# A change to a kernel

A Trainium2 kernel in Tile for eight cores. Each change is traced through the code before it is run; then its result is given, and at the end why.

## The inputs

From the reference program:

~~~python
kernel_name = 'mk_prb_d1_jaxref_r4_9699ae'
_drawn_inputs = setup_float32
def setup_float32(seed: int=0):
    np.random.seed(seed)
    _w = jnp.asarray
    def _L0_attn_setup():
        import jax, jax.numpy as jnp
        import numpy as np
        N_HEADS = 16
        D_MODEL = 256
        SEQ_LEN = 512
        BATCH = 4
        key = jax.random.key(0)
        k1, k2, k3 = jax.random.split(key, 3)
        std = 1.0 / np.sqrt(D_MODEL)
        x = jax.random.normal(k1, (BATCH, SEQ_LEN, D_MODEL), dtype=jnp.float32)
        w_qkv = std * jax.random.normal(k2, (D_MODEL, 3 * D_MODEL), dtype=jnp.float32)
        w_o = std * jax.random.normal(k3, (D_MODEL, D_MODEL), dtype=jnp.float32)
        return {'x': x, 'w_qkv': w_qkv, 'w_o': w_o}
    _L0_attn_in = _L0_attn_setup()
    def _L0_ffn_setup():
        import jax, jax.numpy as jnp
        import numpy as np
        EPS = 1e-09
        key = jax.random.key(0)
        k1, k2, k3, k4 = jax.random.split(key, 4)
        B, T, H, D, E = (2, 512, 256, 256, 8)
        x = jax.random.normal(k1, (B, T, H), dtype=jnp.float32)
        gate_w = jax.random.normal(k2, (E, H), dtype=jnp.float32) * 0.02
        gate_up_proj = jax.random.normal(k3, (E, H, 2 * D), dtype=jnp.float32) * 0.02
        down_proj = jax.random.normal(k4, (E, D, H), dtype=jnp.float32) * 0.02
        return {'x': x, 'gate_w': gate_w, 'gate_up_proj': gate_up_proj, 'down_proj': down_proj}
    _L0_ffn_in = _L0_ffn_setup()
    _d = {'L0_attn_x': _L0_attn_in['x'], 'L0_attn_w_qkv': _L0_attn_in['w_qkv'], 'L0_attn_w_o': _L0_attn_in['w_o'], 'L0_ffn_gate_w': _L0_ffn_in['gate_w'], 'L0_ffn_gate_up_proj': _L0_ffn_in['gate_up_proj'], 'L0_ffn_down_proj': _L0_ffn_in['down_proj']}
    _x0 = _d['L0_attn_x']
    _d['L0_attn_x'] = jax.random.normal(jax.random.fold_in(jax.random.key(0), 1), (4, 2048, 256), dtype=_x0.dtype)
    del _x0
    return _d
def setup_float32(seed=0):
    import zlib
    import numpy as np
    out = dict(_drawn_inputs(seed))
    spreads = {}
    factors = {'L0_ffn_gate_w': 5.39, 'L0_ffn_gate_up_proj': 4.695, 'L0_ffn_down_proj': 4.7}
    for name, (base, spread) in spreads.items():
        noise = np.random.default_rng([zlib.crc32(name.encode()), seed]).standard_normal(out[name].shape)
        drawn = base * np.exp(spread * noise) if base else spread * noise
        out[name] = jnp.asarray(drawn.astype(out[name].dtype))
    for name, factor in factors.items():
        out[name] = (out[name] * factor).astype(out[name].dtype)
    return out
def setup_inputs():
    return {k: jnp.asarray(v).astype(jnp.bfloat16) for k, v in setup_float32(0).items()}
~~~

## The kernel

This version passes the check below.

~~~python
import contextlib
import concourse.bass as bass
import concourse.tile as tile
from concourse import mybir
F32 = mybir.dt.float32
BF = mybir.dt.bfloat16
AF = mybir.ActivationFunctionType
OP = mybir.AluOpType
AX = mybir.AxisListType
T = 2048
D = 256
NT = 16
OWN = 1024
E = 8
GROUPS = [list(range(8))]
CHUNKS = [(128, 128), (256, 256), (768, 256), (512, 256), (0, 128)]
NS = 23
BIG = 3.0e38
SAFE = (60.0 / 16) ** 4
def input_shard_spec():
    return {"L0_attn_x": (("core_a", "core_b"), None, None)}
def chunk_steps(c0, n):
    tiles = []
    for j in range(NT):
        q0 = max(c0, 64 * j)
        if c0 + n > q0:
            tiles.append((j, q0, c0 + n - q0))
    if c0 == 0:
        steps = []
        for g2 in range(2):
            off, cur = 0, []
            for g in (2 * g2, 2 * g2 + 1):
                for (j, q0, w) in tiles:
                    cur.append((g, j, q0, w, off))
                    off += w
            steps.append(dict(c0=c0, n=n, items=cur, used=off, late=[], ends=[2 * g2, 2 * g2 + 1]))
        return steps
    shared = tiles[-2] if n == 256 else None
    bins, cur, off = [], [], 0
    for (j, q0, w) in [t for t in tiles if t is not shared]:
        if off + w > 512:
            bins.append((cur, off))
            cur, off = [], 0
        cur.append((j, q0, w, off))
        off += w
    bins.append((cur, off))
    bins = bins[:1] + bins[-1:] + bins[1:-1] if len(bins) > 2 else bins
    steps = []
    for g in range(4):
        for bi, (items, used) in enumerate(bins):
            last = bi == len(bins) - 1
            steps.append(dict(c0=c0, n=n, items=[(g, *it) for it in items], used=used, late=[], ends=[]))
        if shared and g == 0:
            j, q0, w = shared
            steps.append(dict(c0=c0, n=n, items=[(k, j, q0, w, 128 * k) for k in range(4)], used=512, late=[], ends=[], shared=True))
        if shared:
            j, q0, w = shared
            steps[-1]["late"] = [(g, j, q0, w, 128 * g)]
        steps[-1]["ends"] = [g]
    return steps
def kernel(tc, ins, outs):
    nc = tc.nc
    x, wqkv, wo = ins["L0_attn_x"], ins["L0_attn_w_qkv"], ins["L0_attn_w_o"]
    gw, wgu, wdn = ins["L0_ffn_gate_w"], ins["L0_ffn_gate_up_proj"], ins["L0_ffn_down_proj"]
    out = outs[0]
    ET = mybir.EngineType
    I32, U32 = mybir.dt.int32, mybir.dt.uint32
    RV, G, A, T_ = nc.vector, nc.gpsimd, nc.scalar, nc.tensor
    chain = []
    class Dripping:
        def __getattr__(self, name):
            f = getattr(RV, name)
            def call(*a, **k):
                r = f(*a, **k)
                for _ in range(2):
                    if chain:
                        chain.pop(0)()
                return r
            return call
    V = Dripping()
    pid = nc.partition_id()
    h = pid % 2
    with (
        tc.sbuf_pool(name="const", bufs=1) as cst,
        tc.sbuf_pool(name="work", bufs=2) as wk,
        tc.sbuf_pool(name="probs", bufs=3) as pp,
        tc.psum_pool(name="ring", bufs=3) as ring,
        tc.psum_pool(name="one", bufs=1) as one,
        tc.psum_pool(name="acc", bufs=1) as acc,
        tc.manual_schedule(engines={ET.PE, ET.Activation, ET.DVE, ET.Pool, ET.SP}),
        contextlib.ExitStack() as early_stack,
    ):
        early = early_stack.enter_context(tc.sbuf_pool(name="early", bufs=1))
        late = []
        X = early.tile([128, NT, D], BF, name="X")
        W = cst.tile([128, 2, 3 * D], BF, name="W")
        XO = cst.tile([128, 8, D], BF, name="XO")
        GW = cst.tile([8, D], BF, name="GW")
        WO = cst.tile([128, 2, D], BF, name="WO")
        WG = cst.tile([128, E, 2, 2 * D], BF, name="WG")
        WD = cst.tile([128, E, 2, D], BF, name="WD")
        xv = x[:, :, :].rearrange("o (j p two) d -> two p (o j) d", p=64, two=2)
        xo_src = x[:, :, :].rearrange("o (t p two) d -> two p (o t) d", p=128, two=2)
        wv = wqkv[:, :].rearrange("(c p) n -> p c n", p=128)
        for jc in range(4):
            for e in range(2):
                (nc.sync, nc.scalar)[e].dma_start(out=X[64 * e:64 * e + 64, 4 * jc:4 * jc + 4, :], in_=xv[e][:, 4 * jc:4 * jc + 4, :])
            if jc == 0:
                nc.sync.dma_start(out=W[:, 0, :], in_=wv[:, 0, :])
                nc.scalar.dma_start(out=W[:, 1, :], in_=wv[:, 1, :])
        nc.sync.dma_start(out=GW[:], in_=gw[:, :])
        nc.sync.dma_start(out=XO[:], in_=xo_src[bass.ds(h, 1)].rearrange("o p t d -> (o p) t d"))
        Wk = cst.tile([128, 2, 16, 32], BF, name="Wk")
        Wq = cst.tile([128, 2, 16, 32], BF, name="Wq")
        Va = cst.tile([128, NT, 16, 32], BF, name="Va")
        ones = cst.tile([128, 128], F32, name="ones")
        identf = cst.tile([128, 128], F32, name="identf")
        ident = cst.tile([128, 128], BF, name="ident")
        upper = cst.tile([128, 128], BF, name="upper")
        onesb = cst.tile([128, 128], BF, name="onesb")
        bm = cst.tile([128, 128], F32, name="bm")
        mhalf = cst.tile([128, 8], F32, name="mhalf")
        rowone = cst.tile([128, 1], F32, name="rowone")
        mask = cst.tile([128, 64], BF, name="mask")
        mwide = cst.tile([128, 65], F32, name="mwide")
        big = cst.tile([128, 65], F32, name="big")
        zt = cst.tile([128, D], BF, name="zt")
        tw = cst.tile([128, 8, E], F32, name="tw")
        thr = cst.tile([1, NS], F32, name="thr")
        junk = cst.tile([128, 512], BF, name="junk")
        V.memset(junk[:], 0.0)
        warm = cst.tile([1, 1], F32, name="warm")
        V.memset(warm[:], 0.0)
        A.activation(warm[:], warm[:], AF.Exp)
        G.memset(ones[:], 1.0)
        G.affine_select(out=identf[:], in_=ones[:], pattern=[[-1, 128]], compare_op=OP.is_equal, fill=0.0, base=0, channel_multiplier=1)
        G.memset(mhalf[:], -0.5)
        V.memset(Wq[:, :, :, 16:32], 0.0)
        V.memset(Wk[:, :, :, 16:32], 0.0)
        V.tensor_copy(ident[:], identf[:])
        V.reduce_sum(rowone[:], identf[:].rearrange("p (a b) -> p a b", b=32)[:, :, 16], axis=AX.X)
        V.memset(Va[:, 0:8, :, 16:32], 0.0)
        Wv = W[:].rearrange("p c (h n) -> p c h n", n=48)
        def consts():
            G.memset(big[:], BIG)
            for e in range(2):
                G.affine_select(out=mwide[64 * e:64 * e + 64, :], in_=big[64 * e:64 * e + 64, :], pattern=[[1, 65]], compare_op=OP.is_ge, fill=0.0, base=-1, channel_multiplier=-1)
            G.tensor_copy(mask[0:64, :], mwide[0:64, 1:65])
            G.tensor_copy(mask[64:128, :], mwide[64:128, bass.ds(h, 64)])
            G.memset(zt[:], 0.0)
            nc.sync.dma_start(out=xg[:, :].rearrange("(i p) d -> p i d", p=128), in_=zt[:].unsqueeze(1).broadcast_to([128, NS, D]))
        def consts2():
            G.memset(onesb[:], 1.0)
            G.affine_select(out=upper[:], in_=onesb[:], pattern=[[1, 128]], compare_op=OP.is_gt, fill=0.0, base=0, channel_multiplier=-1)
            for e in range(E):
                G.memset(tw[:, :, e:e + 1], float(E - e))
            for i in range(NS):
                G.memset(thr[:, i:i + 1], 128.0 * i)
            G.memset(bm[:], 0.0)
            for i in range(4):
                G.memset(bm[32 * i:32 * i + 32, 32 * i:32 * i + 32], 1.0)
        xg = nc.dram_tensor("xg_slots", [NS * 128, D], BF, kind="Internal")
        yg = nc.dram_tensor("yg_slots", [NS * 128, D], BF, kind="Internal")
        def weights():
            nc.sync.dma_start(out=WO[:], in_=wo[:, :].rearrange("(c p) n -> p c n", p=128))
            for e2 in range(4):
                for e in (2 * e2, 2 * e2 + 1):
                    nc.sync.dma_start(out=WG[:, e], in_=wgu[e].rearrange("(c p) n -> p c n", p=128))
                nc.sync.dma_start(out=WD[:, 2 * e2:2 * e2 + 2], in_=wdn[2 * e2:2 * e2 + 2].rearrange("e (c p) n -> p e c n", p=128))
        st = cst.tile([128, NT, 6], F32, name="st")
        mv = cst.tile([128, NT, 2], F32, name="mv")
        rstd = cst.tile([128, NT], F32, name="rstd")
        nmr = cst.tile([128, NT], F32, name="nmr")
        XT = cst.tile([128, 2, T], BF, name="XT")
        xs = XT[:].rearrange("p c (j e q) -> p c j e q", e=2, q=64)
        def stats(js):
            for j in js:
                V.bn_stats(st[:, j, :], X[:, j, :])
            for j in js:
                V.bn_aggr(mv[:, j, :], st[:, j, :])
        def rst(q):
            qq = slice(4 * q, 4 * q + 4)
            V.tensor_scalar(rstd[:, qq], mv[:, qq, 1], 1e-5, None, op0=OP.add)
            G.tensor_tensor(rstd[:, qq], rstd[:, qq], mhalf[:, 0:4], op=OP.pow)
        XNs = {}
        def apply(q, engs):
            qq = slice(4 * q, 4 * q + 4)
            XN = XNs[q] = early.tile([128, 4, D], BF, name=f"XN{q % 2}")
            if "act" in engs:
                V.scalar_tensor_tensor(nmr[:, qq], mv[:, qq, 0], -1.0, rstd[:, qq], op0=OP.mult, op1=OP.mult)
            for k in range(4):
                j = 4 * q + k
                if engs[k] == "act":
                    A.activation(XN[:, k, :], X[:, j, :], AF.Identity, bias=nmr[:, j:j + 1], scale=rstd[:, j:j + 1])
                else:
                    eng = V if engs[k] == "dve" else G
                    eng.tensor_scalar(XN[:, k, :], X[:, j, :], mv[:, j, 0:1], rstd[:, j:j + 1], op0=OP.subtract, op1=OP.mult)
        def transp(q, engs=("dve",)):
            pt = one.tile([128, 2, 512], BF, name="M")
            for k in range(4):
                for c in range(2):
                    T_.transpose(pt[:, c, 128 * k:128 * k + 128], XNs[q][:, k, 128 * c:128 * c + 128], ident[:])
            if engs == ("act",):
                A.copy(XT[:, :, 512 * q:512 * q + 512], pt[:])
            else:
                V.tensor_copy(XT[:, :, 512 * q:512 * q + 512], pt[:])
        def transp2(q):
            for c in range(2):
                pt = ring.tile([128, 2, 512], BF, name="S")
                for k in range(4):
                    T_.transpose(pt[:, 0, 128 * k:128 * k + 128], XNs[q][:, k, 128 * c:128 * c + 128], ident[:])
                if c:
                    A.copy(XT[:, c, 512 * q:512 * q + 512], pt[:, 0, :])
                else:
                    V.tensor_copy(XT[:, c, 512 * q:512 * q + 512], pt[:, 0, :])
        def warm_pe(n):
            pt = ring.tile([128, 2, 512], F32, name="S")
            for _ in range(n):
                T_.matmul(pt[:, 0, :], junk[:, 0:128], junk[:], start=True, stop=True)
        KTa = cst.tile([128, 4, T], BF, name="KT")
        QTa = cst.tile([128, 4, OWN], BF, name="QT")
        KT = [KTa[:, g, :] for g in range(4)]
        QT = [QTa[:, g, :] for g in range(4)]
        def kq(g, q, eng="dve", split=False):
            ps = ring.tile([128, 2, 512], F32, name="S")
            pq = one.tile([128, 256], F32, name="M") if split else ps[:, 1, 0:256]
            for c in range(2):
                T_.matmul(ps[:, 0, :], Wk[:, c, 4 * g:4 * g + 4, :].rearrange("p a b -> p (a b)"),
                          XT[:, c, 512 * q:512 * q + 512], start=(c == 0), stop=(c == 1))
            for c in range(2):
                T_.matmul(pq[:, 0:256].rearrange("p (j q) -> p j q", q=64), Wq[:, c, 4 * g:4 * g + 4, :].rearrange("p a b -> p (a b)"),
                          xs[:, c, 4 * q:4 * q + 4, bass.ds(h, 1), :].rearrange("p j o q -> p j (o q)"), start=(c == 0), stop=(c == 1))
            if eng == "act":
                A.activation(KT[g][:, 512 * q:512 * q + 512], ps[:, 0, :], AF.Identity, bias=rowone[:])
            else:
                V.tensor_scalar(KT[g][:, 512 * q:512 * q + 512], ps[:, 0, :], rowone[:], None, op0=OP.add)
            if eng == "act" and not split:
                A.copy(QT[g][:, 256 * q:256 * q + 256], pq[:, 0:256])
            else:
                V.tensor_copy(QT[g][:, 256 * q:256 * q + 256], pq[:, 0:256])
        def proj_v(q, eng="dve"):
            ps = ring.tile([128, 4, D], F32, name="S")
            for k in range(4):
                for c in range(2):
                    T_.matmul(ps[:, k, :].rearrange("p (h n) -> p h n", n=16), XT[:, c, 128 * (4 * q + k):128 * (4 * q + k) + 128], Wv[:, c, :, 32:48], start=(c == 0), stop=(c == 1))
            o = Va[:, 4 * q:4 * q + 4, :, 0:16]
            i_ = ps[:].rearrange("p k (h n) -> p k h n", n=16)
            if eng == "act":
                A.copy(o, i_)
            else:
                V.tensor_copy(o, i_)
        flag = cst.tile([1, 1], I32, name="flag")
        gram = {}
        done = set()
        def grams(which):
            w = (Wq, Wk)[which]
            ps = one.tile([128, 4, 128], F32, name="M")
            for g in range(4):
                for c in range(2):
                    wg = w[:, c, 4 * g:4 * g + 4, :].rearrange("p a b -> p (a b)")
                    T_.matmul(ps[:, g, :], wg, wg, start=(c == 0), stop=(c == 1))
            gram[which] = early.tile([128, 4, 128], BF, name=f"gram{which}")
            V.tensor_tensor(gram[which][:], ps[:], bm[:].unsqueeze(1).broadcast_to([128, 4, 128]), op=OP.mult)
        def bound(part):
            if part == 0:
                ps = one.tile([128, 4, 128], F32, name="M")
                for g in range(4):
                    T_.matmul(ps[:, g, :], gram[0][:, g, :], gram[1][:, g, :], start=True, stop=True)
                gram[2] = early.tile([128, 4, 128], BF, name="gram2")
                gram[3] = early.tile([128, 4], F32, name="gram3")
                for g in range(4):
                    A.activation(gram[2][:, g, :], ps[:, g, :], AF.Square, accum_out=gram[3][:, g:g + 1])
            elif part == 1:
                ps = one.tile([128, 4], F32, name="M")
                T_.matmul(ps[:], bm[:], gram[3][:], start=True, stop=True)
                V.tensor_scalar(gram[3][:], ps[:], SAFE, None, op0=OP.is_le)
            else:
                ps = one.tile([128, 4], F32, name="M")
                T_.matmul(ps[:], ones[:], gram[3][:], start=True, stop=True)
                fl = wk.tile([1, 1], F32, name="fl")
                V.reduce_sum(fl[:], ps[0:1, :], axis=AX.X)
                V.tensor_scalar(flag[:], fl[:], 511.5, None, op0=OP.is_lt)
        GWT = cst.tile([128, 2, E], BF, name="GWT")
        XOT = early.tile([128, 2, OWN], BF, name="XOT")
        XNO = early.tile([128, 8, D], BF, name="XNO")
        so = cst.tile([128, 8, 6], F32, name="so")
        mo = cst.tile([128, 8, 2], F32, name="mo")
        ro = cst.tile([128, 8], F32, name="ro")
        sh = [128, 8, E]
        L, ta, ex, sel1, sel2 = (cst.tile(sh, F32, name=f"rt{i}") for i in range(5))
        lg = cst.tile([128, 9, E], F32, name="lg")
        s1 = cst.tile([128, 8], F32, name="s1")
        s2 = cst.tile([128, 8], F32, name="s2")
        w12 = cst.tile([128, 2, 8], F32, name="w12")
        idx = cst.tile([128, 2, 8], U32, name="idx")
        selb = cst.tile(sh, BF, name="selb")
        cum = cst.tile([128, 9, E], F32, name="cum")
        off = cst.tile([128, E + 1], F32, name="off")
        cnt = cst.tile([128, E], I32, name="cnt")
        cmp = cst.tile([1, NS, E], F32, name="cmp")
        texf = cst.tile([1, NS], F32, name="texf")
        tex = cst.tile([1, NS], I32, name="tex")
        tt = V.tensor_tensor
        rt_ = RV.tensor_tensor
        pc = cst.tile([128, 2, 64], F32, name="pc")
        bc = lambda a: a.unsqueeze(2).broadcast_to(sh)
        sd = nc.dram_tensor("own_st", [2, 64, NT, 3], F32, kind="Internal")
        xd = nc.dram_tensor("own_xn", [2, 64, NT, D], BF, kind="Internal")
        def own_stats():
            nc.sync.dma_start(out=sd[:, :, :, 0:2].rearrange("e p t s -> (e p) t s"), in_=mv[:])
            nc.sync.dma_start(out=sd[:, :, :, 2].rearrange("e p t -> (e p) t"), in_=rstd[:])
            for e in range(2):
                v = sd[bass.ds(h, 1)].rearrange("o p (t two) s -> two (o p) t s", two=2)[e]
                nc.sync.dma_start(out=mo[64 * e:64 * e + 64, :, :], in_=v[:, :, 0:2])
                nc.sync.dma_start(out=ro[64 * e:64 * e + 64, :], in_=v[:, :, 2])
        def own_rows(q):
            nc.sync.dma_start(out=xd[:, :, 4 * q:4 * q + 4, :].rearrange("e p t d -> (e p) t d"), in_=XNs[q][:])
            for e in range(2):
                nc.sync.dma_start(out=XNO[64 * e:64 * e + 64, 2 * q:2 * q + 2, :], in_=xd[bass.ds(h, 1), :, 4 * q:4 * q + 4, :].rearrange("o p (t two) d -> two (o p) t d", two=2)[e])
        def router_t(t2):
            if t2 == 0:
                pg = one.tile([128, 2, E], BF, name="M")
                for c in range(2):
                    T_.transpose(pg[:, c, :], GW[:, 128 * c:128 * c + 128], ident[0:8, 0:8])
                V.tensor_copy(GWT[:], pg[:])
            pt = one.tile([128, 2, 512], BF, name="M")
            for c in range(2):
                for k in range(4):
                    T_.transpose(pt[:, c, 128 * k:128 * k + 128], XO[:, 4 * t2 + k, 128 * c:128 * c + 128], ident[:])
            V.tensor_copy(XOT[:, :, 512 * t2:512 * t2 + 512], pt[:])
        def router_logits():
            pl = one.tile([128, 9, E], F32, name="M")
            for c in range(2):
                T_.matmul(pl[:, 8, :], onesb[:], GWT[:, c, :], start=(c == 0), stop=(c == 1))
            for t in range(8):
                for c in range(2):
                    T_.matmul(pl[:, t, :], XOT[:, c, 128 * t:128 * t + 128], GWT[:, c, :], start=(c == 0), stop=(c == 1))
            RV.tensor_copy(lg[:], pl[:])
            C = lambda f, *a, **k: chain.append(lambda: f(*a, **k))
            C(rt_, ta[:], lg[:, 8:9, :].broadcast_to(sh), mo[:, :, 0:1].broadcast_to(sh), op=OP.mult)
            C(rt_, L[:], lg[:, 0:8, :], ta[:], op=OP.subtract)
            C(rt_, L[:], L[:], bc(ro[:]), op=OP.mult)
            C(RV.tensor_reduce, out=s1[:], in_=L[:], axis=AX.X, op=OP.max)
            C(rt_, ex[:], L[:], bc(s1[:]), op=OP.subtract)
            for k in range(2):
                sk = (sel1, sel2)[k]
                if k:
                    C(RV.scalar_tensor_tensor, L[:], sel1[:], -3e38, L[:], op0=OP.mult, op1=OP.add)
                    C(RV.tensor_reduce, out=s1[:], in_=L[:], axis=AX.X, op=OP.max)
                C(rt_, ta[:], L[:], bc(s1[:]), op=OP.is_equal)
                C(rt_, ta[:], ta[:], tw[:], op=OP.mult)
                C(RV.tensor_reduce, out=s1[:], in_=ta[:], axis=AX.X, op=OP.max)
                C(rt_, sk[:], ta[:], bc(s1[:]), op=OP.is_equal)
            C(rt_, selb[:], sel1[:], sel2[:], op=OP.add)
            C(done.add, "rlc")
        def router_slots():
            pl = one.tile([128, 2, 64], F32, name="M")
            sb = selb[:].rearrange("p t e -> p (t e)")
            T_.matmul(pl[:, 0, :], upper[:], sb, start=True, stop=True)
            T_.matmul(pl[:, 1, :], onesb[:], sb, start=True, stop=True)
            RV.tensor_copy(pc[:], pl[:])
            C = lambda f, *a, **k: chain.append(lambda: f(*a, **k))
            tot = pc[:, 1, :].rearrange("p (t e) -> p t e", e=E)
            RV.memset(cum[:, 0, :], 0.0)
            RV.memset(off[:], 0.0)
            for t in range(8):
                C(rt_, cum[:, t + 1, :], cum[:, t, :], tot[:, t, :], op=OP.add)
            C(RV.tensor_scalar, cnt[:], cum[:, 8, :], 127.0, None, op0=OP.add)
            C(RV.tensor_scalar, cnt[:], cnt[:], -128, None, op0=OP.bitwise_and)
            C(RV.tensor_copy, off[:, 1:E + 1], cnt[:])
            for e in range(1, E):
                C(rt_, off[:, e + 1:e + 2], off[:, e:e + 1], off[:, e + 1:e + 2], op=OP.add)
            C(rt_, ta[:], pc[:, 0, :].rearrange("p (t e) -> p t e", e=E), cum[:, 0:8, :], op=OP.add)
            C(rt_, ta[:], ta[:], off[:, 0:E].unsqueeze(1).broadcast_to(sh), op=OP.add)
            for k in range(2):
                C(rt_, L[:], ta[:], (sel1, sel2)[k][:], op=OP.mult)
                C(RV.tensor_reduce, out=s1[:], in_=L[:], axis=AX.X, op=OP.add)
                C(RV.tensor_copy, idx[:, k, :], s1[:])
            C(done.add, "rslc")
            C(rt_, cmp[:], thr[:].unsqueeze(2).broadcast_to([1, NS, E]), off[0:1, 1:E + 1].unsqueeze(1).broadcast_to([1, NS, E]), op=OP.is_ge)
            C(RV.tensor_reduce, out=texf[:], in_=cmp[:], axis=AX.X, op=OP.add)
            C(RV.tensor_scalar, tex[:], texf[:], 7.0, None, op0=OP.min)
            C(done.add, "tex")
        scat = []
        def scatter(t, k):
            i = G.indirect_dma_start(out=xg[:, :], out_offset=bass.IndirectOffsetOnAxis(ap=idx[:, k, t:t + 1], axis=0), in_=XNO[:, t, :], in_offset=None)
            for p in scat:
                tc.declare_no_dep(i.ins, p.ins.name, reason="slots are unique")
            scat.append(i)
        def router_weights():
            C = lambda f, *a, **k: chain.append(lambda: f(*a, **k))
            A.activation(ex[:], ex[:], AF.Exp)
            C(RV.reduce_sum, s2[:], ex[:], axis=AX.X)
            C(RV.reciprocal, s2[:], s2[:])
            C(rt_, ex[:], ex[:], bc(s2[:]), op=OP.mult)
            C(rt_, ta[:], ex[:], selb[:], op=OP.mult)
            for k in range(2):
                C(RV.reduce_sum, s2[:], ta[:], axis=AX.X)
                C(RV.tensor_scalar, s2[:], s2[:], 1e-9, None, op0=OP.add)
                C(RV.reciprocal, s2[:], s2[:])
                C(rt_, ta[:], ta[:], bc(s2[:]), op=OP.mult)
            for k in range(2):
                C(rt_, L[:], ta[:], (sel1, sel2)[k][:], op=OP.mult)
                C(RV.tensor_reduce, out=s1[:], in_=L[:], axis=AX.X, op=OP.add)
                C(RV.tensor_scalar, w12[:, k, :], s1[:], 0.5, None, op0=OP.mult)
            C(done.add, "rwc")
        FA = cst.tile([128, 8, D], F32, name="FA")
        Ys = []
        xgt, hts = {}, {}
        xgs = {}
        def xg_load(b):
            n = min(4, NS - 4 * b)
            xgs[b] = wk.tile([128, 4, D], BF, name="xgs")
            i = nc.sync.dma_start(out=xgs[b][:, 0:n, :], in_=xg[512 * b:512 * b + 128 * n, :].rearrange("(i p) d -> p i d", p=128))
            for p in scat:
                tc.add_manual_dep(i.ins, p.ins.name, mybir.DependencyInfo(mybir.DependencyClass.Sync, mybir.DependencyReason.DATA), reason="slots written")
        def moe_t(b):
            n = min(4, NS - 4 * b)
            pt = one.tile([128, 2, 512], BF, name="M")
            for k in range(n):
                for c in range(2):
                    T_.transpose(pt[:, c, 128 * k:128 * k + 128], xgs[b][:, k, 128 * c:128 * c + 128], ident[:])
            xgt[b] = wk.tile([128, 2, 512], BF, name="xgt")
            V.tensor_copy(xgt[b][:, :, 0:128 * n], pt[:, :, 0:128 * n])
            hts[b] = wk.tile([128, 4, 2, 128], BF, name="ht")
        tev = {}
        def moe_up(i):
            b, k = i // 4, i % 4
            tev[i] = nc.values_load(tex[0:1, i:i + 1], engines={ET.PE}, min_val=0, max_val=E - 1, skip_runtime_bounds_check_because="a count clamped to 7 by the min above")
            ps = one.tile([128, 4, 128], F32, name="M")
            for gu in range(2):
                for m in range(2):
                    for c in range(2):
                        T_.matmul(ps[:, 2 * gu + m, :], WG[:, bass.ds(tev[i], 1), c, 256 * gu + 128 * m:256 * gu + 128 * m + 128].rearrange("p o n -> p (o n)"),
                                  xgt[b][:, c, 128 * k:128 * k + 128], start=(c == 0), stop=(c == 1))
            gu_ = gus[i] = wk.tile([128, 4, 128], BF, name="gu")
            V.tensor_copy(gu_[:], ps[:])
        gus = {}
        def moe_act(i):
            b, k = i // 4, i % 4
            th = wk.tile([128, 2, 128], BF, name="th")
            A.activation(th[:], gus[i][:, 0:2, :], AF.Tanh, scale=0.5)
            ga = wk.tile([128, 2, 128], BF, name="ga")
            V.scalar_tensor_tensor(ga[:], th[:], 1.0, gus[i][:, 0:2, :], op0=OP.add, op1=OP.mult)
            V.tensor_tensor(hts[b][:, k, :, :], ga[:], gus[i][:, 2:4, :], op=OP.mult)
        def moe_down(b):
            n = min(4, NS - 4 * b)
            ps = ring.tile([128, 4, D], F32, name="S")
            for k in range(n):
                for m in range(2):
                    T_.matmul(ps[:, k, :], hts[b][:, k, m, :], WD[:, bass.ds(tev[4 * b + k], 1), m, :].rearrange("p o n -> p (o n)"), start=(m == 0), stop=(m == 1))
            ys = wk.tile([128, 4, D], BF, name="ys")
            V.tensor_copy(ys[:, 0:n, :], ps[:, 0:n, :])
            nc.sync.dma_start(out=yg[512 * b:512 * b + 128 * n, :].rearrange("(i p) d -> p i d", p=128), in_=ys[:, 0:n, :])
        def pick(t, k):
            G.indirect_dma_start(out=Ys[0][:, k, t, :], in_=yg[:, :], in_offset=bass.IndirectOffsetOnAxis(ap=idx[:, k, t:t + 1], axis=0), out_offset=None)
        early_post = (1, 2, 3)
        def combine(t):
            base = FA[:, t, :] if t in early_post else XO[:, t, :]
            V.scalar_tensor_tensor(FA[:, t, :], Ys[0][:, 0, t, :], w12[:, 0, t:t + 1], base, op0=OP.mult, op1=OP.add)
            o = OB[:, t, :] if t in early_post else FA[:, t, :]
            V.scalar_tensor_tensor(o, Ys[0][:, 1, t, :], w12[:, 1, t:t + 1], FA[:, t, :], op0=OP.mult, op1=OP.add)
        def scores(step):
            tiles = []
            for hp in range(2):
                s = ring.tile([128, 2, 512], F32, name="S")
                for (g, j, q0, w, o) in step["items"]:
                    for i in (2 * hp, 2 * hp + 1):
                        T_.matmul(s[:, i % 2, o:o + w], KT[g][32 * i:32 * i + 32, 128 * j:128 * j + 128],
                                  QT[g][32 * i:32 * i + 32, q0:q0 + w], start=True, stop=True, tile_position=(32 * i, 0))
                tiles.append(s)
            return tiles
        def expo(s, p, hp, used):
            A.activation(p[:, 2 * hp:2 * hp + 2, 0:used], s[:, :, 0:used], AF.Exp, scale=0.0625)
        def masks(step, p):
            for (g, j, q0, w, o) in step["items"]:
                if q0 == 64 * j:
                    V.tensor_tensor(p[:, :, o:o + 64], p[:, :, o:o + 64], mask[:].unsqueeze(1).broadcast_to([128, 4, 64]), op=OP.min)
        O = acc.tile([128, 2, 256], F32, name="O")
        OU = cst.tile([128, 4, OWN], BF, name="OU")
        OB = cst.tile([128, 8, D], BF, name="OB")
        PM = {}
        def values(step, p):
            c0, n = step["c0"], step["n"]
            todo = [(p, it) for it in step["items"]]
            if "shared" in step:
                PM[0] = p
                todo = []
            todo += [(PM[0], it) for it in step["late"]]
            for x_, (pt, (g, j, q0, w, o)) in enumerate(todo):
                stop = g in step["ends"] and (x_ == len(todo) - 1 or todo[x_ + 1][1][0] != g)
                for i in range(4):
                    T_.matmul(O[32 * i:32 * i + 32, g % 2, q0 - c0:q0 - c0 + w], Va[:, j, 4 * g + i, :], pt[:, i, o:o + w],
                              start=(j == 0), stop=stop, tile_position=(0, 32 * i), skip_group_check=True)
            for g in step["ends"]:
                V.tensor_copy(OU[:, g, c0:c0 + n], O[:, g % 2, 0:n])
        pst = {}
        def post(t, part, tail=False):
            pool, nm = (ring, "S") if tail else (one, "M")
            if part == 0:
                po = pool.tile([128, 16, 32], BF, name=nm)
                for g in range(4):
                    T_.transpose(po[:, 4 * g:4 * g + 4, :].rearrange("p a b -> p (a b)"), OU[:, g, 128 * t:128 * t + 128], ident[:])
                rc = wk.tile([128, 16, 1], F32, name="rc")
                V.reciprocal(rc[:], po[:, :, 16:17])
                an = wk.tile([128, 16, 16], BF, name="an")
                tt(an[:], po[:, :, 0:16], rc[:].broadcast_to([128, 16, 16]), op=OP.mult)
                pst[t] = an
            elif part == 1:
                pt = pool.tile([128, 2, 128], BF, name=nm)
                av = pst[t][:].rearrange("p a b -> p (a b)")
                for c in range(2):
                    T_.transpose(pt[:, c, :], av[:, 128 * c:128 * c + 128], ident[:])
                at = wk.tile([128, 2, 128], BF, name="at")
                if tail:
                    A.copy(at[:], pt[:])
                else:
                    V.tensor_copy(at[:], pt[:])
                pst[t] = at
            else:
                pw = pool.tile([128, D], F32, name=nm)
                for c in range(2):
                    T_.matmul(pw[:], pst[t][:, c, :], WO[:, c, :], start=(c == 0), stop=(c == 1))
                if t in early_post:
                    tt(FA[:, t, :], pw[:], XO[:, t, :], op=OP.add)
                else:
                    tt(OB[:, t, :], pw[:], FA[:, t, :], op=OP.add)
        def gather(t0, nt):
            ev = late[0].tile([128, 8, nt * D], BF, name=f"ev{t0}")
            with tc.collective(replica_groups=GROUPS, shared_outs=[ev[:]], sems=1) as cc:
                (recv,) = cc.sems
                inc = cc.remote_dma_broadcast_einops(ev[:], OB[:, t0:t0 + nt, :].rearrange("p t d -> p (t d)"), remote_sem=recv, repeat="R p f -> S p R f")
                cc.wait_inc(recv, inc, acquire=[ev[:]])
            ov = out[:, :, :].rearrange("b (t p two) d -> b two p t d", p=128, two=2)
            for r in range(8):
                (nc.sync if r % 2 == 0 else nc.scalar if t0 == 0 else nc.sync).dma_start(out=ov[r // 2][r % 2][:, t0:t0 + nt, :], in_=ev[:, r, :].rearrange("p (t d) -> p t d", d=D))
        KS = early.tile([128, T], BF, name="KS")
        QS = early.tile([128, 512], BF, name="QS")
        VS = early.tile([128, 4, 32], BF, name="VS")
        def row_maxima():
            kb = early.tile([128, 1922], BF, name="kb")
            G.memset(kb[:], 0.0)
            G.affine_select(out=kb[:], in_=kb[:], pattern=[[-1, 1922]], compare_op=OP.is_ge, fill=-BIG, base=896, channel_multiplier=1)
            with tc.For_i(0, 8, 1) as t:
                with tc.For_i(0, 4, 1) as g:
                    RV.tensor_copy(KS[:], KTa[:, bass.ds(g, 1), :].rearrange("p o n -> p (o n)"))
                    RV.tensor_copy(QS[:, 0:128], QTa[:, bass.ds(g, 1), bass.ds(t * 128, 128)].rearrange("p o n -> p (o n)"))
                    mx = wk.tile([128, 4, 5], F32, name="mx")
                    mt = wk.tile([128, 4, 32], BF, name="mt")
                    RV.memset(mt[:], 0.0)
                    for i in range(4):
                        rows = slice(32 * i, 32 * i + 32)
                        for b in range(4):
                            ps = one.tile([128, 512], F32, name="M")
                            T_.matmul(ps[:], QS[rows, 0:128], KS[rows, 512 * b:512 * b + 512], start=True, stop=True, tile_position=(32 * i, 0))
                            pv = ps[:].rearrange("p (j e q) -> p j e q", e=2, q=64)
                            for e in range(2):
                                u0 = 896 + 256 * b - t * 128
                                if e:
                                    u0 = u0 + 1 - h
                                RV.tensor_tensor(pv[:, :, e, :], pv[:, :, e, :], kb[:, bass.ds(u0, 256)].rearrange("p (j q) -> p j q", q=64), op=OP.add)
                            RV.tensor_reduce(out=mx[:, i, b:b + 1], in_=ps[:], axis=AX.X, op=OP.max)
                    RV.tensor_reduce(out=mx[:, :, 4], in_=mx[:, :, 0:4], axis=AX.X, op=OP.max)
                    RV.tensor_scalar(mt[:, :, 16], mx[:, :, 4], -1.0, None, op0=OP.mult)
                    pt = one.tile([128, 128], BF, name="M")
                    T_.transpose(pt[:], mt[:].rearrange("p a b -> p (a b)"), ident[:])
                    qv = QTa[:, bass.ds(g, 1), bass.ds(t * 128, 128)].rearrange("p o n -> p (o n)")
                    RV.tensor_tensor(qv, qv, pt[:], op=OP.add)
        def redo():
            wd = early.tile([128, 833], BF, name="wd")
            mw = early.tile([128, 832], BF, name="mw")
            acc_ = early.tile([128, 384], F32, name="acc_")
            G.memset(wd[:], BIG)
            for e in range(2):
                G.affine_select(out=wd[64 * e:64 * e + 64, :], in_=wd[64 * e:64 * e + 64, :], pattern=[[1, 833]], compare_op=OP.is_ge, fill=0.0, base=-321, channel_multiplier=-1)
            G.tensor_copy(mw[0:64, :], wd[0:64, 1:833])
            G.tensor_copy(mw[64:128, :], wd[64:128, bass.ds(h, 832)])
            Of = O[:].rearrange("p a b -> p (a b)")[:, 0:384]
            with tc.For_i(0, 4, 1) as g:
                RV.memset(acc_[:], 0.0)
                RV.tensor_copy(QS[:], QTa[:, bass.ds(g, 1), 0:512].rearrange("p o n -> p (o n)"))
                with tc.For_i(0, 8, 1) as j:
                    RV.tensor_copy(KS[:, 0:128], KTa[:, bass.ds(g, 1), bass.ds(j * 128, 128)].rearrange("p o n -> p (o n)"))
                    RV.tensor_copy(VS[:], Va[:, bass.ds(j, 1), bass.ds(g * 4, 4), :].rearrange("p o i n -> p (o i) n"))
                    p = pp.tile([128, 4, 512], BF, name="P")
                    for hp in range(2):
                        sc = ring.tile([128, 2, 512], F32, name="S")
                        for i in (2 * hp, 2 * hp + 1):
                            T_.matmul(sc[:, i % 2, 0:384], KS[32 * i:32 * i + 32, 0:128], QS[32 * i:32 * i + 32, 128:512], start=True, stop=True, tile_position=(32 * i, 0))
                        A.activation(p[:, 2 * hp:2 * hp + 2, 0:384], sc[:, :, 0:384], AF.Exp, scale=0.0625)
                    for i in range(4):
                        RV.tensor_tensor(p[:, i, 0:384], p[:, i, 0:384], mw[:, bass.ds(448 - j * 64, 384)], op=OP.min)
                    for i in range(4):
                        T_.matmul(Of[32 * i:32 * i + 32, :], VS[:, i, :], p[:, i, 0:384], start=True, stop=True, tile_position=(0, 32 * i), skip_group_check=True)
                    RV.tensor_tensor(acc_[:], acc_[:], Of, op=OP.add)
                RV.tensor_copy(OU[:, bass.ds(g, 1), 128:512].rearrange("p o n -> p (o n)"), acc_[:])
        steps = []
        for (c0, n) in CHUNKS:
            steps += chunk_steps(c0, n)
        ns = len(steps)
        GUARD = sum(1 for s in steps if s["c0"] in (128, 256))
        A.copy(Wk[:, 0, :, 0:16], Wv[:, 0, :, 16:32])
        A.copy(Wq[:, 0, :, 0:16], Wv[:, 0, :, 0:16])
        A.copy(Wk[:, 1, :, 0:16], Wv[:, 1, :, 16:32])
        A.copy(Wq[:, 1, :, 0:16], Wv[:, 1, :, 0:16])
        stats(range(4))
        rst(0)
        stats(range(4, 6))
        warm_pe(9)
        apply(0, ("dve", "act", "dve", "act"))
        consts()
        consts2()
        stats(range(6, 8))
        rst(1)
        transp2(0)
        own_rows(0)
        apply(1, ("dve",) * 4)
        kq(0, 0, "act", True)
        V.memset(Va[:, 0:8, :, 16:17], 1.0)
        stats(range(8, 12))
        rst(2)
        F = lambda f, *a: (lambda: f(*a))
        fills = []
        def fill(kind, name, f, *reqs):
            fills.append((kind, name, f, reqs))
        def va_pads(q):
            V.memset(Va[:, 4 * q:4 * q + 4, :, 16:32], 0.0)
            V.memset(Va[:, 4 * q:4 * q + 4, :, 16:17], 1.0)
        fill("R", "k10", F(kq, 1, 0, "act"))
        fill("R", "v0", F(proj_v, 0))
        fill("M", "x1", F(transp, 1))
        fill("N", "xo1", F(own_rows, 1))
        fill("R", "k20", F(kq, 2, 0, "act"))
        fill("N", "st3", lambda: (stats(range(12, 16)), rst(3)))
        fill("R", "k30", F(kq, 3, 0, "act"))
        fill("N", "os", own_stats, "st3")
        fill("N", "a2", F(apply, 2, ("pool",) * 4))
        fill("R", "k01", F(kq, 0, 1, "act"))
        fill("R", "v1", F(proj_v, 1))
        fill("N", "w", weights)
        fill("M", "rt0", F(router_t, 0))
        fill("R", "k11", F(kq, 1, 1))
        fill("M", "rt1", F(router_t, 1))
        fill("R", "k21", F(kq, 2, 1))
        fill("N", "a3", F(apply, 3, ("pool",) * 4), "st3")
        fill("R", "k31", F(kq, 3, 1))
        fill("M", "rl", router_logits, "rt1", "os")
        fill("N", "va2", F(va_pads, 2))
        fill("M", "rsl", router_slots, "rlc")
        fill("M", "x2", F(transp, 2), "a2")
        fill("N", "xo2", F(own_rows, 2), "a2")
        fill("N", "xo3", F(own_rows, 3), "a3")
        fill("N", "sc", lambda: [scatter(t, k) for t in range(8) for k in range(2)], "rslc", "xo1", "xo2", "xo3")
        fill("M", "x3", F(transp, 3), "a3")
        for g in range(4):
            fill("R", f"k{g}2", F(kq, g, 2), "x2")
            if g == 0:
                fill("M", "gr0", F(grams, 0))
        fill("N", "va3", F(va_pads, 3))
        fill("R", "v2", F(proj_v, 2), "x2", "va2")
        fill("M", "gr1", F(grams, 1))
        for g in range(4):
            fill("R", f"k{g}3", F(kq, g, 3), "x3")
        fill("R", "v3", F(proj_v, 3), "x3", "va3")
        for i in range(3):
            fill("M", f"bd{i}", F(bound, i), "gr1" if i == 0 else f"bd{i - 1}")
        fill("N", "rw", router_weights, "tex")
        NB = (NS + 3) // 4
        for b in range(NB):
            fill("N", f"xl{b}", F(xg_load, b), "sc", "tex", *([f"t{b - 2}"] if b > 1 else []))
        for b in range(NB):
            n = min(4, NS - 4 * b)
            fill("M", f"t{b}", F(moe_t, b), f"xl{b}", "arrived")
            for k in range(n):
                fill("M", f"u{4 * b + k}", F(moe_up, 4 * b + k), f"t{b}")
                fill("A", f"a{4 * b + k}_", F(moe_act, 4 * b + k), f"u{4 * b + k}")
            if b:
                fill("R", f"d{b - 1}", F(moe_down, b - 1), f"a{4 * b - 1}_")
            if b in (1, 2, 3):
                for q in range(3):
                    fill("M", f"p{b}{q}", F(post, b, q), "guard", *([f"p{b}{q - 1}"] if q else []))
        fill("R", f"d{NB - 1}", F(moe_down, NB - 1), f"a{NS - 1}_")
        order = (1, 2, 3, 6, 7, 4, 5, 0)
        picked = {}
        for t in order:
            fill("P", f"pk{t}", F(lambda t: ([pick(t, k) for k in range(2)], picked.update({t: now[0]})), t), f"d{NB - 1}")
        for i, t in enumerate(order):
            fill("C", f"cb{t}", F(combine, t), f"here{t}", "rwc", *([f"p{t}2"] if t < 4 and t else []))
            if t == 3:
                fill("N", "g1", F(gather, 1, 3), "cb1", "cb2", "cb3")
        for t, ch in ((6, "chunk2"), (7, "chunk2"), (4, "chunk3"), (5, "chunk3")):
            for q in range(3):
                fill("M" if t != 5 else "R", f"p{t}{q}", F(post, t, q, t == 5), ch, *([f"p{t}{q - 1}"] if q else [f"cb{t}"]))
        fill("N", "g6", F(gather, 6, 2), "p62", "p72")
        fill("N", "g4", F(gather, 4, 2), "p42", "p52")
        def run(f):
            fills.remove(f)
            for r in f[3]:
                need(r)
            if f[2]:
                f[2]()
            done.add(f[1])
        def need(nm):
            while nm not in done and nm in ("rlc", "rslc", "tex", "rwc"):
                chain.pop(0)()
            if nm.startswith("here"):
                need("pk" + nm[4:])
                done.add(nm)
            if nm not in done:
                fs = [f for f in fills if f[1] == nm]
                assert fs, nm
                run(fs[0])
        def pick_fill(kind):
            for f in fills:
                if f[0] == kind and all(r in done for r in f[3]):
                    return f
        def step_needs(si):
            st_ = steps[si]
            need_ = {(g, j // 4) for (g, j, *_r) in st_["items"]} | {(g, q // 256) for (g, j, q0, w, o) in st_["items"] for q in range(q0, q0 + w, 64)}
            return [f"k{g}{q}" for g, q in sorted(need_) if (g, q) != (0, 0)]
        prs = {}
        def p_tile(si):
            shared = "shared" in steps[si]
            prs[si] = pp.tile([128, 4, 512], BF, name="PS" if shared else "P", bufs=1 if shared else 3)
            return prs[si]
        ps0 = scores(steps[0])
        p_tile(0)
        for hp in range(2):
            expo(ps0[hp], prs[0], hp, steps[0]["used"])
        def finish_masks(si):
            masks(steps[si], prs[si])
        def finish_values(si):
            for (g, j, *_r) in steps[si]["items"]:
                need(f"v{j // 4}")
            values(steps[si], prs.pop(si))
            if 3 in steps[si]["ends"]:
                done.add(f"chunk{[c for c, _n in CHUNKS].index(steps[si]['c0'])}")
        def some(*kinds):
            for kind in kinds:
                f = pick_fill(kind)
                if f:
                    run(f)
        need("k10")
        need("v0")
        age = [0]
        now = [0]
        for si in range(ns):
            now[0] = si
            nxt = si + 1 < ns
            guard = si + 1 == GUARD
            if guard:
                need("bd2")
                finish_masks(si)
                finish_values(si)
                while chain:
                    chain.pop(0)()
                fv = nc.values_load(flag[0:1, 0:1], min_val=0, max_val=1, skip_runtime_bounds_check_because="a comparison result")
                with tc.If(fv > 0, preferred_fallthrough_block=False):
                    row_maxima()
                    redo()
                done.add("guard")
            if si == GUARD + 6:
                early_stack.close()
                late.append(early_stack.enter_context(tc.sbuf_pool(name="late", bufs=1, reuse_waits="tile")))
                Ys.append(late[0].tile([128, 2, 8, D], BF, name="Y"))
            if nxt:
                for nm in step_needs(si + 1):
                    need(nm)
                s = scores(steps[si + 1])
                p = p_tile(si + 1)
                expo(s[0], p, 0, steps[si + 1]["used"])
            if not guard:
                finish_masks(si)
            some("R")
            if not guard:
                finish_values(si)
            if "sc" in done:
                age[0] += 1
                if age[0] > 10:
                    done.add("arrived")
            some("A", "M")
            if nxt:
                expo(s[1], p, 1, steps[si + 1]["used"])
            for t in [t for t, v in picked.items() if v + 5 <= si]:
                done.add(f"here{t}")
            some("N", "N", "C", "P")
            print("step", si, steps[si]["c0"], steps[si]["used"], [it[:2] for it in steps[si]["items"]], [f[1] for f in fills[:4]], len(fills))
        while fills:
            run(fills[0])
        for q in range(3):
            post(0, q, True)
        gather(0, 1)
~~~

## The check

Each version is built for the chip and then run in the instruction-level simulator with its race detector on. The run must end, and the outputs must be finite and agree with the reference within bounds. A version can fail by a data race, a semaphore race, a deadlock, NaN or inf, wrong values, a read of memory that it has not written, or a refusal by the build. The simulator fills memory that was never written with NaN and refuses most reads of bytes that still belong to an earlier tile. Tile gives a tile its slot at its first write; tiles of one tag take their slots in the order in which the code first writes them, while other ready work may be reordered; a deadlock over slots is found when the kernel is built.

## Change 1, to the kernel above

~~~diff
--- before.py
+++ after.py
@@ -416,7 +416,7 @@
                 tc.add_manual_dep(i.ins, p.ins.name, mybir.DependencyInfo(mybir.DependencyClass.Sync, mybir.DependencyReason.DATA), reason="slots written")
         def moe_t(b):
             n = min(4, NS - 4 * b)
-            pt = one.tile([128, 2, 512], BF, name="M")
+            pt = ring.tile([128, 2, 512], BF, name="S")
             for k in range(n):
                 for c in range(2):
                     T_.transpose(pt[:, c, 128 * k:128 * k + 128], xgs[b][:, k, 128 * c:128 * c + 128], ident[:])
@@ -496,7 +496,7 @@
                 V.tensor_copy(OU[:, g, c0:c0 + n], O[:, g % 2, 0:n])
         pst = {}
         def post(t, part, tail=False):
-            pool, nm = (ring, "S") if tail else (one, "M")
+            pool, nm = (one, "M") if tail is False else (ring, "S")
             if part == 0:
                 po = pool.tile([128, 16, 32], BF, name=nm)
                 for g in range(4):
@@ -670,7 +670,7 @@
             fill("N", f"xl{b}", F(xg_load, b), "sc", "tex", *([f"t{b - 2}"] if b > 1 else []))
         for b in range(NB):
             n = min(4, NS - 4 * b)
-            fill("M", f"t{b}", F(moe_t, b), f"xl{b}", "arrived")
+            fill("R", f"t{b}", F(moe_t, b), f"xl{b}", "arrived", *([f"u{4 * b - 5}"] if b > 1 else []))
             for k in range(n):
                 fill("M", f"u{4 * b + k}", F(moe_up, 4 * b + k), f"t{b}")
                 fill("A", f"a{4 * b + k}_", F(moe_act, 4 * b + k), f"u{4 * b + k}")
@@ -678,7 +678,7 @@
                 fill("R", f"d{b - 1}", F(moe_down, b - 1), f"a{4 * b - 1}_")
             if b in (1, 2, 3):
                 for q in range(3):
-                    fill("M", f"p{b}{q}", F(post, b, q), "guard", *([f"p{b}{q - 1}"] if q else []))
+                    fill("R", f"p{b}{q}", F(post, b, q, None), "guard", *([f"p{b}{q - 1}"] if q else []))
         fill("R", f"d{NB - 1}", F(moe_down, NB - 1), f"a{NS - 1}_")
         order = (1, 2, 3, 6, 7, 4, 5, 0)
         picked = {}
~~~

### Trace

1. Hunks in order.
 - `moe_t`: its transpose target moves from pool `one`, tag "M", to `ring`, tag "S"; the shape [128,2,512] BF stays.
 - `post`: the pool choice becomes `(one, "M") if tail is False else (ring, "S")`.
 - Fill `t{b}`: kind M becomes R, and for b>1 it also requires `u{4b-5}`.
 - Fills `p{b}{q}`, b=1..3: kind M becomes R, with `tail=None`.

2. Do the banks fit? A ring slot is 2·512·4 = 4096 bytes, two banks; three slots take 6, "M" takes 1 and `O` takes 1, so 8 in all. The moved tiles are 2048 bytes (`pt`), 1024 (`po`), 512 (`pt` of part 1) and 1024 (`pw`). All fit inside a slot, so no slot grows. `transp2` already writes BF transposes into "S". VectorE evacuates the moved tiles, and the Trainium skill (PSUM) lets it read PSUM at any dtype.

3. What does `tail=None` select? None is not False, so the ring is used. `if tail:` is falsy, so part 1 evacuates with `V.tensor_copy(at[:], pt[:])`. Calls with t=4,6,7 pass `t == 5`, which is False, and get "M"; t=5 and the closing `post(0, q, True)` get the ring as before. Every other operand is unchanged.

4. Can a ring tile wedge the engines? In a step the PE writes s[0] and s[1], and `expo(s[0]...)` goes to ScalarE at once. `some("R")` then writes at most one more tile, and `expo(s[1]...)` comes later. With slots a, b, c, s[0] and s[1] hold a and b and the R tile takes c. Slot c was last held by a tile whose reader is already issued. The R tile is emptied by VectorE without waiting for s[1]. The next step's scores need slots emptied by `expo` or by that VectorE copy, both earlier in program order. `some` only picks a fill whose requirements are done, so no second tile is pulled in through `need`. No cycle arises here.

5. Could `t{b}` now overtake the readers of its `xgt` slot? Tag "xgt" has two buffers, so `xgt[2]` replaces `xgt[0]`, read by u0..u3. The added requirement for b=2 is `u3`; for b=3, `u7`; for b=5, `u15`, the last of batch 3. Each is the last reader of batch b-2, so all reads are issued before the write. Batches 0 and 1 take fresh slots. The requirements run u → t{b-2} and hold no loop.

6. `xgs`: `xg_load(b)` still requires `t{b-2}`, so its slot's transposes are issued first. `t{b}` still requires `xl{b}` and "arrived". The load itself carries manual Sync dependencies on every scatter.

7. Does `hts` now run too far ahead? `ht` has two buffers and gets its slot at the first write, in `moe_act`. So a8 must follow d0 in program order, or VectorE would wait for a PE instruction issued later. Counting from the step of t0: u0 is in step 0; a0 and u1 in step 1, since `some("A", "M")` runs A first; u3 in step 3; a3 in step 4. In the R list d0 stands before t2. t2 becomes ready after step 3 and goes in step 4, because d0 still lacks a3; d0 goes in step 5. a8 falls in step 9 at the earliest. Middle trip: u7 in step 7, t3 in step 8, d1 after a7 in step 9, a12 in step 13. Each down stage keeps about four steps in hand.

8. Do the posts in R eat that margin? GUARD = 4 + 13 = 17. The nine posts become ready after the guard and take one R turn each, behind k and v fills. d0 precedes p1x in the list, and d1 follows only p1x and t2, so even pending posts delay a down stage by at most three or so turns. "arrived" also needs more than ten steps after "sc", which favours the posts finishing first.

9. `gu`, two buffers: u{i} shares a step with a{i-1}, which goes first, so a{i-2} is always issued. If M stalls on other work, A only catches up further.

10. Do the posts still see final data? "guard" stays required, so `OU` from chunks 128 and 256, possibly rewritten by `redo`, is ready. The parts stay chained by `p{b}{q-1}`, and `combine` still requires `p{t}2`. Sitting before `finish_values` changes only the PE order: `O` is untouched, and `OU` columns 128–511 were copied in earlier steps.

11. Partial batch b=5: n=3, with transposes and copy both covering columns 0..383, and u20..u22 reading only those. Nothing unwritten is read. The final drain runs `fills[0]` in list order with `need`, which satisfies the new requirement as well.

12. The riskiest new access is the `xgt[b]` copy, which may now run ahead of the up-projections; `*([f"u{4 * b - 5}"] if b > 1 else [])` closes it. The `ht` ordering rests on the fill pacing of steps 7 and 8 and holds with margin. The forecast is a pass, with a slot deadlock as the residual risk.

Verdict before the run: it passes the check (chance of passing: 88 in 100).

### Result

The version passed the check.

## Why change 1 passed

A near version deadlocked:

~~~text
concourse.bass_interp.DeadlockException: Deadlock detected!
Tile xgt_1691 (needed by I-1692, InstTensorCopy from kernel.py::74) is waiting for a slot of tag 'xgt' (without tag= or offset=, a tile's tag is its name) of pool 'work' (bufs=2); all of that tag's slots are held by xgt_1588, xgt_1637.
Tile M_1770 (needed by I-1771, InstMatmult from kernel.py::434) is waiting for a slot of tag 'M' (without tag= or offset=, a tile's tag is its name) of pool 'one' (bufs=1); all of that tag's slots are held by M_1710.
If the tiles on a line above must be live at the same time, raise bufs= for their tag or give some of them another tag.
[cut]
~~~

From that version to this one:

~~~diff
--- before.py
+++ after.py
@@ -671,5 +671,5 @@
         for b in range(NB):
             n = min(4, NS - 4 * b)
-            fill("R", f"t{b}", F(moe_t, b), f"xl{b}", "arrived")
+            fill("R", f"t{b}", F(moe_t, b), f"xl{b}", "arrived", *([f"u{4 * b - 5}"] if b > 1 else []))
             for k in range(n):
                 fill("M", f"u{4 * b + k}", F(moe_up, 4 * b + k), f"t{b}")
~~~

The place most likely to break is tag "xgt" of `wk`, which has two buffers. `t{b}` now runs through `some("R")`, apart from the `moe_up` fills of kind "M". `xgt[2]` needs the slot of `xgt[0]`, which frees only after u0..u3. The added `*([f"u{4 * b - 5}"] if b > 1 else [])` makes t2 wait for u3, t3 for u7, t4 for u11 and t5 for u15, so every reader of the old tile precedes the new first write in program order.

The near version lacked only that requirement, and its message shows the result. The copy into `xgt_1691` waits for a slot held by `xgt_1588` and `xgt_1637`. A matmul waits for "M", held by `M_1710`. Line 434, counted from the hunk headers, is the `T_.matmul` of `moe_up`; likely `M_1710` is an earlier `moe_up` tile whose `V.tensor_copy(gu_[:], ps[:])` stands behind the blocked copy on VectorE. The xgt slot then needs matmuls that need that copy. The message names the slots and the waiting instructions, not the reader that still holds each slot.

Deciding rule: a tile takes its slot at its first write, and the last readers of the tile it replaces must not need work queued behind that write; having them and the work they need earlier in program order, as the repair does, ensures it. This comes from the stated slot rule and the message. In the kernel before the change, `t{b}` and `u` shared kind "M" and list order, so u3 preceded t2. Tile found the deadlock while building, so nothing reached a chip.

The trace in hindsight. Step 5 decided it, with the right slot and the right line, and the near version's message confirms that hazard. Three side statements are false. Step 4: "The R tile is emptied by VectorE" fails for `kq` fills k20, k30 and k01 with "act" and for part 1 of post 5, which ScalarE empties; the moved tiles do use VectorE. Step 8: "d1 follows only p1x and t2" omits t0, t1, d0 and the k and v fills; and six post parts, not three, precede d2 in the list. Step 10: "changes only the PE order" is too narrow, since the VectorE work of those posts also moves ahead of the `V.tensor_copy(OU[...])` in `values` when a step ends a group; the data stay the same. Recounted as right: 8 banks, GUARD 17, u3, u7, u15, 384 columns. The pass settles the open doubt of steps 7 and 8 about `ht` pacing for this schedule only.

To carry over. When a producer fill moves to another kind in a hand-ordered schedule, check for each tag it writes that the last readers of the tile it replaces (here, for "xgt" with its two buffers, the tile two back) are forced ahead of the new first write.
